# A change to a kernel

A Trainium2 kernel in raw Bass. Each change is traced through the code before it is run; then its result is given, and at the end why.

## The kernel

This version passes the check below. Parts that the changes do not touch are left out, as marked.

~~~python
from contextlib import ExitStack
import concourse.bass as bass
from concourse import mybir
P = 128
ALU = mybir.AluOpType
ACT = mybir.ActivationFunctionType
F32 = mybir.dt.float32
U32 = mybir.dt.uint32
AX_X = mybir.AxisListType.X
LN_EPS = 1e-5
MASK_ADD = -10000.0
NEG_HUGE = -3.0e38
# ... lines 13 to 16 left out
QBLK = 16
class Chain:
    def __init__(self, eng, sem, per_tile):
        self.eng, self.sem, self.per_tile = eng, sem, per_tile
    def begin(self, tile):
        self.base, self.n = tile * self.per_tile, 0
# ... lines 23 to 27 left out
    def end(self):
        assert self.n == self.per_tile, (self.n, self.per_tile)
def perceiver_layer(nc, x, ctx_1024, xw_q, xw_k, xw_v, xw_o, sw_q, sw_k, sw_v, sw_o, sb_o,
                    w_gate, w_up, w_down, out):
    B, SQ, D = x.shape
    SK = ctx_1024.shape[1]
    XI = xw_q.shape[1]
    F = w_gate.shape[0]
    H = 16
    XD, SD = XI // H, D // H
    N = B * SQ
    T = N // P
    BT = P // SQ
    KD = D // P
# ... lines 42 to 44 left out
    NB, FB = D // QBLK, F // QBLK
# ... lines 46 to 48 left out
    HT = P // SD
    with ExitStack() as ctx:
        def sb(name, shape, dt=F32):
            return ctx.enter_context(nc.sbuf_tensor(name, shape, dt))
        def sem(name):
            return ctx.enter_context(nc.semaphore(name))
        bank = [ctx.enter_context(nc.psum_tensor(f"bank{i}", [P, 512], F32)) for i in range(4)]
        bank45 = ctx.enter_context(nc.psum_tensor("bank45", [P, 2, 512], F32))
        bank67 = ctx.enter_context(nc.psum_tensor("bank67", [P, 2, 512], F32))
# ... lines 58 to 60 left out
        ident = sb("ident", [P, P])
# ... lines 62 to 65 left out
        swq, swk, swv, swo = (sb(n, [P, KD, D]) for n in ("swq", "swk", "swv", "swo"))
        bo_rows = sb("bo_rows", [P, D])
        wgT = sb("wgT", [P, KD, F])
        wuT = sb("wuT", [P, KD, F])
        wdT = sb("wdT", [P, FC, D])
        neg_half = sb("neg_half", [P, T])
        key_mask = sb("key_mask", [P, SK])
        causal = sb("causal", [P, SQ])
        head_rows = sb("head_rows", [P, HT])
        xall = sb("xall", [P, T, D])
        NBLK = 2 * FC * NB + KD * FB
        WB = -(-NBLK // T)
        WS = WB * QBLK
# ... lines 79 to 82 left out
        with ExitStack() as st1:
            def psb(name, shape, dt=F32):
                return st1.enter_context(nc.sbuf_tensor("x_" + name, shape, dt))
# ... lines 86 to 88 left out
            xn, c_now = psb("xn", [P, D]), psb("c_now", [P, D])
# ... lines 90 to 107 left out
            w_cur, w_pow = psb("w_cur", [P, WS]), psb("w_pow", [P, WS])
            w_xn = psb("w_xn", [P, WS])
            w_amax, w_scale, w_inv = psb("w_amax", [P, WB]), psb("w_scale", [P, WB]), psb("w_inv", [P, WB])
# ... lines 111 to 123 left out
            s_s, s_sh, s_e, s_p = sem("scores"), sem("shifted"), sem("exp_ready"), sem("probsT_ready")
# ... lines 125 to 135 left out
            with nc.Block() as block:
# ... lines 137 to 201 left out
                def _(pe):
# ... lines 203 to 224 left out
                    def scores(t):
                        pe.wait_ge(s_qc, t + 1)
                        pe.wait_ge(s_kc, t + 1)
                        for j in range(XP):
                            for b in range(BT):
                                last = nc.tensor.matmul(bank[0][b * SQ:(b + 1) * SQ, j * 2 * SQ:(j + 1) * 2 * SQ],
                                                        qT[:, j, b * SQ:(b + 1) * SQ],
                                                        kb[:, j, b].rearrange("p h k -> p (h k)"),
                                                        start=True, stop=True, tile_position=(0, b * SQ))
                        last.then_inc(s_s, 1)
                    def project_v(t):
                        for half in range(2):
                            for k in range(KD):
                                last = nc.tensor.matmul(bank45[:, half, :], xcT[:, KD + k, :],
                                                        xwv[:, k, half * 512:(half + 1) * 512],
                                                        start=(k == 0), stop=(k == KD - 1))
                        last.then_inc(s_v, 1)
# ... lines 242 to 250 left out
                    def output(t):
                        pe.wait_ge(s_oc, t + 1)
                        for j in range(XP):
                            last = nc.tensor.matmul(bank[1][:, 0:D], oT[:, j, :], xwo[:, j, :],
                                                    start=(j == 0), stop=(j == XP - 1))
                        last.then_inc(s_y, 1)
# ... lines 257 to 289 left out
                def _(act):
                    def turned(src):
                        return src.rearrange("p (k n) -> p k n", n=P)
# ... lines 293 to 298 left out
                    def exp(t):
                        act.wait_ge(s_sh, t + 1)
                        nc.scalar.activation(pr[:], pr[:], ACT.Exp).then_inc(s_e, 1)
                    def copy_v(t):
                        act.wait_ge(s_v, t + 1)
                        nc.scalar.copy(v[:].rearrange("p (a n) -> p a n", a=2), bank45[:]).then_inc(s_vc, 1)
# ... lines 305 to 320 left out
                def _(dve):
                    def tile_of(buf, t):
                        return buf[:, bass.ds(t, 1), :].rearrange("p o d -> p (o d)")
                    def normalise(t):
                        nc.vector.tensor_scalar(xn[:], tile_of(xall, t), mv[:, bass.ds(t, 1), 0:1].rearrange(
                            "p o e -> p (o e)"), rstd[:, bass.ds(t, 1)], ALU.subtract, ALU.mult)
                        nc.vector.tensor_copy(c_now[:], tile_of(crows, t)).then_inc(s_xn, 1)
                    def spread_k(t):
                        dve.wait_ge(s_k, t + 1)
                        for a in range(2):
                            for i in range(2):
                                rows = slice(i * XD, (i + 1) * XD)
                                last = nc.vector.tensor_copy(
                                    kb[rows, 4 * a:4 * a + 4, :, i, :].rearrange("p j b k -> p (j b) k"),
                                    bank[2 + a][rows, :].rearrange("p (n k) -> p n k", k=SQ))
                        last.then_inc(s_kc, 1)
                    def softmax_shift(t):
# ... lines 338 to 343 left out
                        nc.vector.tensor_tensor(pr[:], pr[:], pm[:].unsqueeze(2).to_broadcast([P, H, SQ]),
                                                ALU.subtract).then_inc(s_sh, 1)
# ... lines 346 to 353 left out
                    def softmax_divide(t):
                        dve.wait_ge(s_e, t + 1)
                        step(nc.vector.tensor_reduce(psum_[:], pr[:], AX_X, ALU.add))
                        step(nc.vector.reciprocal(pinv[:], psum_[:]))
                        step(nc.vector.tensor_tensor(pr[:], pr[:], pinv[:].unsqueeze(2).to_broadcast([P, H, SQ]),
                                                     ALU.mult))
                        for b in range(BT):
                            rows = slice(b * SQ, (b + 1) * SQ)
                            step(nc.vector.transpose(pT[rows, :, rows], pr[rows, :, :]))
                        dve.sem_inc(s_p, 1)
# ... lines 364 to 372 stand in the diff
                                                ALU.add).then_inc(s_x1, 1)
                    dve.sem_inc(s_x1, 1)
                    dve.sem_inc(s_slu, 1)
                    start = Chain(dve, s_ln, 2 * T + 2)
                    start.begin(0)
                    start(nc.vector.memset(q_top[:], 0.0))
                    dve.wait_ge(s_x, 16)
                    for t in range(T):
# ... lines 381 to 385 left out
                    dve.sem_inc(s_ve, 1)
                    dve.wait_ge(s_rstd, 1)
                    dve.wait_ge(s_c, 16 * BT)
# ... lines 389 to 397 left out
                    nc.vector.tensor_copy(reach[:], bank[1][:, 0:XP]).then_inc(s_dp, 1)
# ... lines 399 to 461 left out
        with ExitStack() as st1:
            def psb(name, shape, dt=F32):
                return st1.enter_context(nc.sbuf_tensor("g_" + name, shape, dt))
            xnT = psb("xnT_all", [P, KD, N])
            stats = psb("ln_stats", [P, T, 6])
            mv = psb("ln_mv", [P, T, 2])
            ve = psb("ln_ve", [P, T])
            rstd = psb("ln_rstd", [P, T])
            xn = psb("ln_xn", [P, 2, D])
# ... lines 471 to 484 left out
            sc = psb("scores", [P, 2, SK])
# ... lines 486 to 518 left out
            with nc.Block() as block:
# ... lines 520 to 543 left out
                def _(pe):
                    with failed(pe):
# ... lines 546 to 555 left out
                        with pe.Fori(0, B) as b:
# ... lines 557 to 589 left out
                            def scores(g):
                                for r in range(HG):
                                    h = g * HG + r
                                    last = nc.tensor.matmul(bank[1 + g % 2][r * SQ:(r + 1) * SQ, 0:SK], qz[:, h, :],
                                                            kT[:, h // 2, :], start=True, stop=True,
                                                            tile_position=(0, r * SQ))
                                last.then_inc(s_s, 1)
# ... lines 597 to 662 left out
                def _(dve):
                    with failed(dve):
# ... lines 665 to 673 left out
                        nc.vector.tensor_scalar(ve[:], mv[:, :, 1], LN_EPS, None, ALU.add).then_inc(s_ve, 1)
                        dve.wait_ge(s_rstd, 1)
                        for t in range(T):
                            if t >= 2:
                                dve.wait_ge(s_xt, t - 1)
                            nc.vector.tensor_scalar(xn[:, t % 2, :], xall[:, t, :], mv[:, t, 0:1], rstd[:, t:t + 1],
                                                    ALU.subtract, ALU.mult).then_inc(s_xn, 1)
# ... lines 681 to 684 left out
                        with dve.Fori(0, B) as b:
                            step.begin(b)
                            dve.wait_ge(s_q, b + 1)
                            for half in range(2):
                                rows = slice(half * XD, (half + 1) * XD)
                                nc.vector.tensor_copy(
                                    qz[rows, :, :].rearrange("p (j o) q -> p o j q", o=2)[:, half],
                                    bank[0][rows, 0:XP * SQ].rearrange("p (j q) -> p j q", j=XP)).then_inc(s_qc, 1)
                            for g in range(G):
# ... lines 694 to 701 left out
                                step(nc.vector.tensor_scalar(sc[:, g % 2, :], sc[:, g % 2, :], einv[:, g:g + 1], None,
                                                             ALU.mult))
                                dve.sem_inc(s_p, 1)
                            step.end()
                        dve.wait_ge(s_yl, 16)
                        nc.vector.tensor_tensor(xall[:].rearrange("p t d -> p (t d)"),
                                                xall[:].rearrange("p t d -> p (t d)"),
                                                xnT[:].rearrange("p k n -> p (k n)"), ALU.add).then_inc(s_x1, 1)
                        dve.wait_ge(s_x1, 1)
# ... lines 711 to 724 stand in the diff
            a_pT = psb("a_pT", [P, H, P])
            a_o = psb("a_o", [P, D])
            a_oT = psb("a_oT", [P, KD, P])
            a_res = psb("a_res", [P, D])
            f_stats, f_mv, f_ve, f_rstd = psb("f_stats", [P, 6]), psb("f_mv", [P, 4]), psb("f_ve", [P, 1]), \
                psb("f_rstd", [P, 1])
            f_xn = psb("f_xn", [P, D])
            f_pow = psb("f_pow", [P, F])
            f_amax, f_scale, f_inv = psb("f_amax", [P, FB]), psb("f_scale", [P, FB]), psb("f_inv", [P, FB])
            f_xq = psb("f_xq", [P, D])
            f_xqT = psb("f_xqT", [P, KD, P])
            f_th = psb("f_tanh", [P, F])
            f_h = psb("f_h", [P, F])
            f_hn = psb("f_hn", [P, F])
            f_hq = psb("f_hq", [P, F])
# ... lines 740 to 817 stand in the diff
                                last = nc.tensor.matmul(bank[2][b * SQ:(b + 1) * SQ, j * HT * SQ:(j + 1) * HT * SQ],
                                                        a_qT[:, j, b * SQ:(b + 1) * SQ],
# ... lines 820 to 972 stand in the diff
                            in1=causal[:].unsqueeze(1).to_broadcast([P, H, SQ]), op0=ALU.mult, op1=ALU.add))
# ... lines 974 to 1040 stand in the diff
    nc.vector.tensor_scalar(mv[:, 1:2], stats[:, 1:2], stats[:, 4:5], 0.5, ALU.subtract, ALU.mult)
# ... lines 1042 to 1059 stand in the diff
def kernel(**inputs):
    import numpy as _np
    import concourse.bacc as _bacc
    from concourse import mybir as _mybir
    from concourse.bass_utils import run_bass_kernel_spmd as _run
    nc = _bacc.Bacc("TRN2", target_bir_lowering=False, num_devices=1)
    arrays, args = {}, []
    for name in _INS:
        a = _np.ascontiguousarray(inputs[name])
# ... lines 1069 to 1077 left out
~~~

## The check

Each version is built for the chip and then run in the instruction-level simulator with its race detector on. The run must end, and the outputs must be finite and agree with the reference within bounds. A version can fail by a data race, a semaphore race, a deadlock, NaN or inf, wrong values, a read of memory that it has not written, or a refusal by the build. The simulator fills memory that was never written with NaN and refuses most reads of bytes that still belong to an earlier tile.

## Change 1, to the kernel above

~~~diff
--- before.py
+++ after.py
@@ -364,9 +364,11 @@
                     def weight_slice(t):
                         cols = w_raw[:, bass.ds(t * WS, WS)]
                         step(nc.vector.tensor_scalar(w_cur[:], cols, 1.0, None, ALU.mult))
-                        quantise(nc, step, w_cur[:].rearrange("p (n e) -> p n e", e=QBLK),
-                                 w_xn[:].rearrange("p (n e) -> p n e", e=QBLK), w_pow[:], w_amax[:], w_scale[:],
-                                 w_inv[:], WB, cols.rearrange("p (n e) -> p n e", e=QBLK), s_wq)
+                        w_blocks = w_xn[:].rearrange("p (n e) -> p n e", e=QBLK)
+                        scale_blocks(nc, step, w_cur[:].rearrange("p (n e) -> p n e", e=QBLK), w_blocks, w_amax[:],
+                                     w_scale[:], w_inv[:], WB)
+                        round_blocks(nc, step, w_blocks, w_pow[:], w_scale[:], WB,
+                                     cols.rearrange("p (n e) -> p n e", e=QBLK), s_wq)
                     def add_residual(t):
                         dve.wait_ge(s_y, t + 1)
                         nc.vector.tensor_tensor(tile_of(xall, t), bank[1][:, 0:D], tile_of(xall, t),
@@ -711,14 +713,15 @@
         with ExitStack() as st2:
             def psb(name, shape, dt=F32):
                 return st2.enter_context(nc.sbuf_tensor(name, shape, dt))
-            a_stats, a_mv, a_ve, a_rstd = psb("a_stats", [P, 6]), psb("a_mv", [P, 4]), psb("a_ve", [P, 1]), \
-                psb("a_rstd", [P, 1])
-            a_xn = psb("a_xn", [P, D])
-            a_xnT = psb("a_xnT", [P, KD, P])
+            n_stats, n_mv, n_ve, n_rstd = psb("n_stats", [P, 6]), psb("n_mv", [P, 4]), psb("n_ve", [P, 1]), \
+                psb("n_rstd", [P, 1])
+            n_xn = psb("n_xn", [P, D])
+            n_xnT = psb("n_xnT", [P, KD, P])
             a_qT = psb("a_qT", [P, KD, P])
             a_kb = psb("a_kblocks", [P, KD, BT, HT, SQ])
             a_v = psb("a_v", [P, D])
             a_s = psb("a_s", [P, H, SQ])
+            a_sT = psb("a_sT", [P, H, SQ])
             a_m = psb("a_m", [P, H])
             a_sum = psb("a_sum", [P, H])
             a_inv = psb("a_inv", [P, H])
@@ -740,78 +743,65 @@
             f_hqT = psb("f_hqT", [P, FC, P])
             f_out = psb("f_out", [P, D])
             s_clear = sem("pads_cleared")
-            s_a = sem("a_dve_steps")
-            s_a_ve, s_a_rstd, s_a_xn = sem("a_var_ready"), sem("a_rstd_ready"), sem("a_xn_ready")
-            s_a_xt, s_a_xc = sem("a_xn_turned"), sem("a_xnT_ready")
-            s_a_k, s_a_kb = sem("a_k_projected"), sem("a_kblocks_ready")
-            s_a_q, s_a_qc = sem("a_q_projected"), sem("a_qT_ready")
+            s_n, s_a, s_f = sem("n_dve_steps"), sem("a_dve_steps"), sem("f_dve_steps")
+            s_n_ve, s_n_rstd, s_n_xn = sem("n_var_ready"), sem("n_rstd_ready"), sem("n_xn_ready")
+            s_n_xt, s_n_xc = sem("n_xn_turned"), sem("n_xnT_ready")
+            s_a_k0, s_a_kb0 = sem("a_k0_projected"), sem("a_kblocks0_ready")
+            s_a_qk, s_a_qc, s_a_kb1 = sem("a_q_k1_projected"), sem("a_qT_ready"), sem("a_kblocks1_ready")
             s_a_v, s_a_vc = sem("a_v_projected"), sem("a_v_ready")
             s_a_s, s_a_sh, s_a_e = sem("a_scores"), sem("a_shifted"), sem("a_exp_ready")
-            s_a_p = sem("a_probsT_ready")
+            s_a_st, s_a_pd, s_a_pa = sem("a_exp_turned"), sem("a_probsT_dve_ready"), sem("a_probsT_act_ready")
             s_a_o, s_a_oc = sem("a_out"), sem("a_out_ready")
             s_a_ot, s_a_otc = sem("a_out_turned"), sem("a_outT_ready")
             s_a_y, s_a_res, s_x2 = sem("a_y_projected"), sem("a_residual_ready"), sem("x2_ready")
-            s_f = sem("f_dve_steps")
             s_f_ve, s_f_rstd = sem("f_var_ready"), sem("f_rstd_ready")
             s_f_xq, s_f_xt, s_f_xc = sem("f_xq_ready"), sem("f_xq_turned"), sem("f_xqT_ready")
-            s_f_g, s_f_u, s_f_th = sem("f_gate"), sem("f_up"), sem("f_tanh_ready")
+            s_f_g, s_f_u, s_f_th, s_f_h = sem("f_gate"), sem("f_up"), sem("f_tanh_ready"), sem("f_hidden_ready")
             s_f_hq, s_f_ht, s_f_hc = sem("f_hq_ready"), sem("f_hq_turned"), sem("f_hqT_ready")
             s_f_d, s_f_out, s_stored = sem("f_down"), sem("f_out_ready"), sem("out_stored")
-            A_STEPS, F_STEPS = 9 + BT, 4 + 8 + 2 + 8
-            def tiles(eng, attention, feed_forward):
-                attention(0, None)
-                with eng.Fori(1, T) as t:
-                    attention(t, t - 1)
-                feed_forward(T - 1)
+            N_STEPS, A_STEPS, F_STEPS = 3, 5, 3 + 1 + 8 + 1 + 8
+            def steps(eng, step):
+                step(-1, False, True, False, False)
+                step(0, True, True, False, False)
+                step(1, True, True, True, False)
+                with eng.Fori(2, T - 1) as t:
+                    step(t, True, True, True, True)
+                step(T - 1, True, False, True, True)
+                step(T, False, False, True, True)
+                step(T + 1, False, False, False, True)
             with nc.Block() as block:
                 @block.sync
                 def _(sp):
                     sp.sem_inc(s_stored, 16)
                     with sp.Fori(0, T) as t:
-                        sp.wait_ge(s_f_out, t + 2)
+                        sp.wait_ge(s_f_out, t + 1)
                         sp.dma_start(out_dram[:, bass.ds(t, 1), :].rearrange("p o d -> p (o d)"),
                                      f_out[:]).then_inc(s_stored, 16)
                     sp.wait_ge(s_stored, 16 * T + 16)
                 @block.gpsimd
                 def _(pool):
-                    def a_ln(t):
-                        pool.wait_ge(s_a_ve, t + 1)
-                        nc.gpsimd.tensor_tensor(a_rstd[:], a_ve[:], neg_half[:, 0:1], ALU.pow).then_inc(s_a_rstd, 1)
-                        pool.wait_ge(s_x2, t)
+                    def root(ve, rstd, ready, done, t):
+                        pool.wait_ge(ready, t + 1)
+                        nc.gpsimd.tensor_tensor(rstd[:], ve[:], neg_half[:, 0:1], ALU.pow).then_inc(done, 1)
+                    def residual(t):
+                        pool.wait_ge(s_a_sh, t + 1)
                         nc.gpsimd.tensor_tensor(a_res[:], xall[:, bass.ds(t, 1), :].rearrange("p o d -> p (o d)"),
                                                 bo_rows[:], ALU.add).then_inc(s_a_res, 1)
-                    def f_ln(t):
-                        pool.wait_ge(s_f_ve, t + 1)
-                        nc.gpsimd.tensor_tensor(f_rstd[:], f_ve[:], neg_half[:, 0:1], ALU.pow).then_inc(s_f_rstd, 1)
-                    a_ln(0)
-                    with pool.Fori(1, T) as t:
-                        a_ln(t)
-                        f_ln(t - 1)
-                    f_ln(T - 1)
+                    def step(t, attend, project, gate, down):
+                        if gate:
+                            root(f_ve, f_rstd, s_f_ve, s_f_rstd, t - 1)
+                        if project:
+                            root(n_ve, n_rstd, s_n_ve, s_n_rstd, t + 1)
+                        if attend:
+                            pool.wait_ge(s_clear, 2)
+                            residual(t)
+                    steps(pool, step)
                 @block.tensor
                 def _(pe):
                     pe.wait_ge(s_clear, 2)
-                    def a_turn_x(t):
-                        pe.wait_ge(s_a_xn, t + 1)
-                        for k in range(KD):
-                            last = nc.tensor.transpose(bank[0][:, k * P:(k + 1) * P], a_xn[:, k * P:(k + 1) * P],
-                                                       ident[:])
-                        last.then_inc(s_a_xt, 1)
-                    def a_project(t):
-                        pe.wait_ge(s_a_xc, t + 1)
-                        for w, dst, done in ((swk, bank[2], s_a_k), (swq, bank[1], s_a_q)):
-                            for j in range(KD):
-                                for k in range(KD):
-                                    last = nc.tensor.matmul(dst[:, j * P:(j + 1) * P], w[:, k, j * P:(j + 1) * P],
-                                                            a_xnT[:, k, :], start=(k == 0), stop=(k == KD - 1))
-                            last.then_inc(done, 1)
-                        pe.wait_ge(s_x2, t)
-                        for k in range(KD):
-                            last = nc.tensor.matmul(bank[3][:, 0:D], a_xnT[:, k, :], swv[:, k, :],
-                                                    start=(k == 0), stop=(k == KD - 1))
-                        last.then_inc(s_a_v, 1)
-                    def a_scores(t):
-                        pe.wait_ge(s_a_kb, t + 1)
+                    def scores(t):
+                        pe.wait_ge(s_a_kb0, t + 1)
+                        pe.wait_ge(s_a_kb1, t + 1)
                         pe.wait_ge(s_a_qc, t + 1)
                         for j in range(KD):
                             for b in range(BT):
@@ -820,153 +810,186 @@
                                                         a_kb[:, j, b].rearrange("p h k -> p (h k)"),
                                                         start=True, stop=True, tile_position=(0, b * SQ))
                         last.then_inc(s_a_s, 1)
-                    def a_values(t):
-                        pe.wait_ge(s_a_p, t + 1)
-                        pe.wait_ge(s_a_vc, t + 1)
-                        for h in range(H):
-                            last = nc.tensor.matmul(bank[1][:, h * SD:(h + 1) * SD], a_pT[:, h, :],
-                                                    a_v[:, h * SD:(h + 1) * SD], start=True, stop=True)
-                        last.then_inc(s_a_o, 1)
-                    def a_turn_o(t):
-                        pe.wait_ge(s_a_oc, t + 1)
-                        for k in range(KD):
-                            last = nc.tensor.transpose(bank[0][:, k * P:(k + 1) * P], a_o[:, k * P:(k + 1) * P],
-                                                       ident[:])
-                        last.then_inc(s_a_ot, 1)
-                    def a_output(t):
-                        pe.wait_ge(s_a_otc, t + 1)
-                        for k in range(KD):
-                            last = nc.tensor.matmul(bank[3][:, 0:D], a_oT[:, k, :], swo[:, k, :],
-                                                    start=(k == 0), stop=(k == KD - 1))
-                        last.then_inc(s_a_y, 1)
-                    def f_turn_x(t):
-                        pe.wait_ge(s_f_xq, t + 1)
-                        for k in range(KD):
-                            last = nc.tensor.transpose(bank45[:, 0, k * P:(k + 1) * P], f_xq[:, k * P:(k + 1) * P],
-                                                       ident[:])
-                        last.then_inc(s_f_xt, 1)
-                    def f_gate_up(t):
-                        pe.wait_ge(s_f_xc, t + 1)
-                        for w, dst, done in ((wgT, bank45, s_f_g), (wuT, bank67, s_f_u)):
-                            if dst is bank67:
-                                pe.wait_ge(s_f_out, t + 1)
-                            for k in range(KD):
-                                for c0, c1 in ((0, 512), (512, F)):
-                                    last = nc.tensor.matmul(dst[:, c0 // 512, 0:c1 - c0], f_xqT[:, k, :],
-                                                            w[:, k, c0:c1], start=(k == 0), stop=(k == KD - 1))
-                            last.then_inc(done, 1)
-                    def f_turn_h(t):
+                    def turn_h(t):
                         pe.wait_ge(s_f_hq, t + 1)
                         for c in range(FC):
                             m = P if c < FC - 1 else FR
                             last = nc.tensor.transpose(bank45[0:m, c // 4, (c % 4) * P:(c % 4 + 1) * P],
                                                        f_hq[:, c * P:c * P + m], ident[:])
                         last.then_inc(s_f_ht, 1)
-                    def f_down(t):
+                    def turn_xn(t):
+                        pe.wait_ge(s_n_xn, t + 1)
+                        for k in range(KD):
+                            last = nc.tensor.transpose(bank[0][:, k * P:(k + 1) * P], n_xn[:, k * P:(k + 1) * P],
+                                                       ident[:])
+                        last.then_inc(s_n_xt, 1)
+                    def down_product(t, shifted):
                         pe.wait_ge(s_f_hc, t + 1)
+                        if shifted is not None:
+                            pe.wait_ge(s_a_sh, shifted)
                         for c in range(FC):
-                            last = nc.tensor.matmul(bank67[:, 0, 0:D], f_hqT[:, c, :], wdT[:, c, :],
+                            last = nc.tensor.matmul(bank[2][:, 0:D], f_hqT[:, c, :], wdT[:, c, :],
                                                     start=(c == 0), stop=(c == FC - 1))
                         last.then_inc(s_f_d, 1)
-                    def both(t, f):
-                        a_turn_x(t)
-                        a_project(t)
-                        if f is not None:
-                            f_turn_x(f)
-                        a_scores(t)
-                        if f is not None:
-                            f_gate_up(f)
-                        a_values(t)
-                        a_turn_o(t)
-                        a_output(t)
-                        if f is not None:
-                            f_turn_h(f)
-                            f_down(f)
-                    def tail(f):
-                        f_turn_x(f)
-                        f_gate_up(f)
-                        f_turn_h(f)
-                        f_down(f)
-                    tiles(pe, both, tail)
+                    def turn_xq(t):
+                        pe.wait_ge(s_f_xq, t + 1)
+                        for k in range(KD):
+                            last = nc.tensor.transpose(bank67[:, 1, k * P:(k + 1) * P], f_xq[:, k * P:(k + 1) * P],
+                                                       ident[:])
+                        last.then_inc(s_f_xt, 1)
+                    def gate_up(t):
+                        pe.wait_ge(s_f_xc, t + 1)
+                        for w, dst, done in ((wgT, bank45, s_f_g), (wuT, bank67, s_f_u)):
+                            for k in range(KD):
+                                for c0, c1 in ((0, 512), (512, F)):
+                                    last = nc.tensor.matmul(dst[:, c0 // 512, 0:c1 - c0], f_xqT[:, k, :],
+                                                            w[:, k, c0:c1], start=(k == 0), stop=(k == KD - 1))
+                            last.then_inc(done, 1)
+                    def values(t):
+                        pe.wait_ge(s_a_vc, t + 1)
+                        pe.wait_ge(s_a_pd, t + 1)
+                        pe.wait_ge(s_a_pa, t + 1)
+                        for h in range(H):
+                            last = nc.tensor.matmul(bank[1][:, h * SD:(h + 1) * SD], a_pT[:, h, :],
+                                                    a_v[:, h * SD:(h + 1) * SD], start=True, stop=True)
+                        last.then_inc(s_a_o, 1)
+                    def project_qk(t, added):
+                        pe.wait_ge(s_n_xc, t + 1)
+                        if added is not None:
+                            pe.wait_ge(s_f_out, added)
+                        for w, j, dst in ((swk, 0, bank[2][:, 0:P]), (swq, 0, bank[3][:, 0:P]),
+                                          (swq, 1, bank[3][:, P:2 * P]), (swk, 1, bank[3][:, 2 * P:3 * P])):
+                            for k in range(KD):
+                                last = nc.tensor.matmul(dst, w[:, k, j * P:(j + 1) * P], n_xnT[:, k, :],
+                                                        start=(k == 0), stop=(k == KD - 1))
+                            if w is swk:
+                                last.then_inc(s_a_qk if j else s_a_k0, 1)
+                    def project_v(t, hidden):
+                        if hidden is not None:
+                            pe.wait_ge(s_f_h, hidden)
+                        for k in range(KD):
+                            last = nc.tensor.matmul(bank67[:, 1, D:2 * D], n_xnT[:, k, :], swv[:, k, :],
+                                                    start=(k == 0), stop=(k == KD - 1))
+                        last.then_inc(s_a_v, 1)
+                    def turn_o(t):
+                        pe.wait_ge(s_a_oc, t + 1)
+                        for k in range(KD):
+                            last = nc.tensor.transpose(bank[0][:, k * P:(k + 1) * P], a_o[:, k * P:(k + 1) * P],
+                                                       ident[:])
+                        last.then_inc(s_a_ot, 1)
+                    def output(t):
+                        pe.wait_ge(s_a_otc, t + 1)
+                        for k in range(KD):
+                            last = nc.tensor.matmul(bank[1][:, 0:D], a_oT[:, k, :], swo[:, k, :],
+                                                    start=(k == 0), stop=(k == KD - 1))
+                        last.then_inc(s_a_y, 1)
+                    def step(t, attend, project, gate, down):
+                        if attend:
+                            scores(t)
+                        if down:
+                            turn_h(t - 2)
+                        if project:
+                            turn_xn(t + 1)
+                        if down:
+                            down_product(t - 2, t + 1 if attend else None)
+                        if gate:
+                            turn_xq(t - 1)
+                            gate_up(t - 1)
+                        if attend:
+                            pe.wait_ge(s_x2, t + 1)
+                            values(t)
+                        if project:
+                            project_qk(t + 1, t - 1 if down else None)
+                        if attend:
+                            turn_o(t)
+                        if project:
+                            project_v(t + 1, t if gate else None)
+                        if attend:
+                            output(t)
+                    steps(pe, step)
                 @block.scalar
                 def _(act):
                     act.wait_ge(s_clear, 2)
                     def turned(src, n):
                         return src.rearrange("p (k n) -> p k n", n=P)[:, 0:n, :]
-                    def a_copy_x(t):
-                        act.wait_ge(s_a_xt, t + 1)
-                        nc.scalar.copy(a_xnT[:], turned(bank[0][:, :], KD)).then_inc(s_a_xc, 1)
-                    def a_copy_qv(t):
-                        act.wait_ge(s_a_q, t + 1)
-                        nc.scalar.copy(a_qT[:], turned(bank[1][:, :], KD)).then_inc(s_a_qc, 1)
-                        act.wait_ge(s_a_v, t + 1)
-                        nc.scalar.copy(a_v[:], bank[3][:, 0:D]).then_inc(s_a_vc, 1)
-                    def a_exp(t):
-                        act.wait_ge(s_a_sh, t + 1)
-                        nc.scalar.activation(a_s[:], a_s[:], ACT.Exp).then_inc(s_a_e, 1)
-                    def a_copy_o(t):
-                        act.wait_ge(s_a_o, t + 1)
-                        nc.scalar.copy(a_o[:], bank[1][:, 0:D]).then_inc(s_a_oc, 1)
-                    def a_copy_oT(t):
-                        act.wait_ge(s_a_ot, t + 1)
-                        nc.scalar.copy(a_oT[:], turned(bank[0][:, :], KD)).then_inc(s_a_otc, 1)
-                    def f_copy_x(t):
-                        act.wait_ge(s_f_xt, t + 1)
-                        nc.scalar.copy(f_xqT[:], turned(bank45[:, 0, :], KD)).then_inc(s_f_xc, 1)
-                    def f_tanh(t):
-                        act.wait_ge(s_f_g, t + 1)
-                        nc.scalar.activation(f_th[:], bank45[:].rearrange("p a n -> p (a n)")[:, 0:F], ACT.Tanh,
-                                             scale=0.5).then_inc(s_f_th, 1)
-                    def f_copy_h(t):
+                    def copy_h(t):
                         act.wait_ge(s_f_ht, t + 1)
                         src = bank45[:].rearrange("p a (c n) -> p (a c) n", n=P)
                         nc.scalar.copy(f_hqT[0:FR, FC - 1, :], src[0:FR, FC - 1, :])
                         nc.scalar.copy(f_hqT[:, 0:FC - 1, :], src[:, 0:FC - 1, :]).then_inc(s_f_hc, 1)
-                    def both(t, f):
-                        a_copy_x(t)
-                        a_copy_qv(t)
-                        if f is not None:
-                            f_copy_x(f)
-                        a_exp(t)
-                        if f is not None:
-                            f_tanh(f)
-                        a_copy_o(t)
-                        a_copy_oT(t)
-                        if f is not None:
-                            f_copy_h(f)
-                    def tail(f):
-                        f_copy_x(f)
-                        f_tanh(f)
-                        f_copy_h(f)
-                    tiles(act, both, tail)
+                    def copy_xn(t):
+                        act.wait_ge(s_n_xt, t + 1)
+                        nc.scalar.copy(n_xnT[:], turned(bank[0][:, :], KD)).then_inc(s_n_xc, 1)
+                    def exp(t):
+                        act.wait_ge(s_a_sh, t + 1)
+                        nc.scalar.activation(a_s[:], a_s[:], ACT.Exp).then_inc(s_a_e, 1)
+                    def copy_xq(t):
+                        act.wait_ge(s_f_xt, t + 1)
+                        nc.scalar.copy(f_xqT[:], turned(bank67[:, 1, :], KD)).then_inc(s_f_xc, 1)
+                    def scatter(t):
+                        act.wait_ge(s_a_st, t + 1)
+                        for b in (2, 3):
+                            rows = slice(b * SQ, (b + 1) * SQ)
+                            last = nc.scalar.copy(a_pT[rows, :, rows], a_sT[rows, :, :])
+                        last.then_inc(s_a_pa, 1)
+                    def tanh(t):
+                        act.wait_ge(s_f_g, t + 1)
+                        nc.scalar.activation(f_th[:], bank45[:].rearrange("p a n -> p (a n)")[:, 0:F], ACT.Tanh,
+                                             scale=0.5).then_inc(s_f_th, 1)
+                    def copy_qk(t):
+                        act.wait_ge(s_a_qk, t + 1)
+                        nc.scalar.copy(a_qT[:], turned(bank[3][:, :], KD)).then_inc(s_a_qc, 1)
+                        for h in range(HT):
+                            last = nc.scalar.activation(a_kb[:, 1, :, h, :],
+                                                        bank[3][:, 2 * P:3 * P].rearrange("p (b k) -> p b k", b=BT),
+                                                        ACT.Copy, scale=head_rows[:, h:h + 1])
+                        last.then_inc(s_a_kb1, 1)
+                    def copy_v(t):
+                        act.wait_ge(s_a_v, t + 1)
+                        nc.scalar.copy(a_v[:], bank67[:, 1, D:2 * D]).then_inc(s_a_vc, 1)
+                    def copy_oT(t):
+                        act.wait_ge(s_a_ot, t + 1)
+                        nc.scalar.copy(a_oT[:], turned(bank[0][:, :], KD)).then_inc(s_a_otc, 1)
+                    def step(t, attend, project, gate, down):
+                        if down:
+                            copy_h(t - 2)
+                        if project:
+                            copy_xn(t + 1)
+                        if attend:
+                            exp(t)
+                        if gate:
+                            copy_xq(t - 1)
+                        if attend:
+                            scatter(t)
+                        if gate:
+                            tanh(t - 1)
+                        if project:
+                            copy_qk(t + 1)
+                        if attend:
+                            copy_oT(t)
+                        if project:
+                            copy_v(t + 1)
+                    steps(act, step)
                 @block.vector
                 def _(dve):
-                    dve.sem_inc(s_f_out, 1)
                     nc.vector.memset(a_pT[:], 0.0).then_inc(s_clear, 1)
                     nc.vector.memset(f_hqT[:], 0.0).then_inc(s_clear, 1)
+                    dve.sem_inc(s_x2, 1)
                     dve.wait_ge(s_clear, 2)
+                    n_step = Chain(dve, s_n, N_STEPS)
                     a_step = Chain(dve, s_a, A_STEPS)
                     f_step = Chain(dve, s_f, F_STEPS)
                     def tile_of(t):
                         return xall[:, bass.ds(t, 1), :].rearrange("p o d -> p (o d)")
-                    def a_norm(t):
+                    def blocks(a):
+                        return a.rearrange("p (n e) -> p n e", e=QBLK)
+                    def statistics(t, chain, stats, mv, ve, done):
+                        chain.begin(t)
+                        chain(nc.vector.bn_stats(stats[:], tile_of(t)))
+                        variance(nc, chain, stats, mv)
+                        nc.vector.tensor_scalar(ve[:], mv[:, 3:4], LN_EPS, None, ALU.add).then_inc(done, 1)
+                    def shift(t):
                         a_step.begin(t)
-                        a_step(nc.vector.bn_stats(a_stats[:], tile_of(t)))
-                        variance(nc, a_step, a_stats, a_mv)
-                        nc.vector.tensor_scalar(a_ve[:], a_mv[:, 3:4], LN_EPS, None, ALU.add).then_inc(s_a_ve, 1)
-                        dve.wait_ge(s_a_rstd, t + 1)
-                        nc.vector.tensor_scalar(a_xn[:], tile_of(t), a_mv[:, 0:1], a_rstd[:], ALU.subtract,
-                                                ALU.mult).then_inc(s_a_xn, 1)
-                    def a_spread_k(t):
-                        dve.wait_ge(s_a_k, t + 1)
-                        for j in range(KD):
-                            last = nc.vector.tensor_tensor(
-                                a_kb[:, j],
-                                bank[2][:, j * P:(j + 1) * P].rearrange("p (b k) -> p b k", b=BT).unsqueeze(2)
-                                .to_broadcast([P, BT, HT, SQ]),
-                                head_rows[:].unsqueeze(1).unsqueeze(3).to_broadcast([P, BT, HT, SQ]), ALU.mult)
-                        last.then_inc(s_a_kb, 1)
-                    def a_softmax(t):
                         dve.wait_ge(s_a_s, t + 1)
                         a_step(nc.vector.scalar_tensor_tensor(
                             out=a_s[:], in0=bank[2][:].rearrange("p (h k) -> p h k", h=H), scalar=D ** -0.5,
@@ -974,67 +997,96 @@
                         a_step(nc.vector.tensor_reduce(a_m[:], a_s[:], AX_X, ALU.max))
                         nc.vector.tensor_tensor(a_s[:], a_s[:], a_m[:].unsqueeze(2).to_broadcast([P, H, SQ]),
                                                 ALU.subtract).then_inc(s_a_sh, 1)
-                    def a_normalise(t):
-                        dve.wait_ge(s_a_e, t + 1)
-                        a_step(nc.vector.tensor_reduce(a_sum[:], a_s[:], AX_X, ALU.add))
-                        a_step(nc.vector.reciprocal(a_inv[:], a_sum[:]))
-                        a_step(nc.vector.tensor_tensor(a_s[:], a_s[:],
-                                                       a_inv[:].unsqueeze(2).to_broadcast([P, H, SQ]), ALU.mult))
-                        for b in range(BT):
-                            rows = slice(b * SQ, (b + 1) * SQ)
-                            a_step(nc.vector.transpose(a_pT[rows, :, rows], a_s[rows, :, :]))
-                        dve.sem_inc(s_a_p, 1)
-                    def a_add(t):
-                        dve.wait_ge(s_a_y, t + 1)
-                        dve.wait_ge(s_a_res, t + 1)
-                        a_step(nc.vector.tensor_tensor(tile_of(t), bank[3][:, 0:D], a_res[:], ALU.add))
-                        dve.sem_inc(s_x2, 1)
-                        a_step.end()
-                    def f_norm(t):
-                        f_step.begin(t)
-                        f_step(nc.vector.bn_stats(f_stats[:], tile_of(t)))
-                        variance(nc, f_step, f_stats, f_mv)
-                        nc.vector.tensor_scalar(f_ve[:], f_mv[:, 3:4], LN_EPS, None, ALU.add).then_inc(s_f_ve, 1)
+                    def normalise_f(t):
                         dve.wait_ge(s_f_rstd, t + 1)
                         f_step(nc.vector.tensor_scalar(f_xn[:], tile_of(t), f_mv[:, 0:1], f_rstd[:], ALU.subtract,
                                                        ALU.mult))
-                        xv = f_xn[:].rearrange("p (n e) -> p n e", e=QBLK)
-                        quantise(nc, f_step, xv, xv, f_pow[:, 0:D], f_amax[:, 0:NB], f_scale[:, 0:NB],
-                                 f_inv[:, 0:NB], NB, f_xq[:].rearrange("p (n e) -> p n e", e=QBLK), s_f_xq)
-                    def f_hidden(t):
+                        xv = blocks(f_xn[:])
+                        scale_blocks(nc, f_step, xv, xv, f_amax[:, 0:NB], f_scale[:, 0:NB], f_inv[:, 0:NB], NB)
+                        round_blocks(nc, f_step, xv, f_pow[:, 0:D], f_scale[:, 0:NB], NB, blocks(f_xq[:]), s_f_xq)
+                    def normalise_n(t):
+                        dve.wait_ge(s_n_rstd, t + 1)
+                        nc.vector.tensor_scalar(n_xn[:], tile_of(t), n_mv[:, 0:1], n_rstd[:], ALU.subtract,
+                                                ALU.mult).then_inc(s_n_xn, 1)
+                    def sums(t):
+                        dve.wait_ge(s_a_e, t + 1)
+                        nc.vector.transpose(a_sT[:], a_s[:]).then_inc(s_a_st, 1)
+                        a_step(nc.vector.tensor_reduce(a_sum[:], a_s[:], AX_X, ALU.add))
+                        dve.wait_ge(s_a_st, t + 1)
+                        for b in (0, 1):
+                            rows = slice(b * SQ, (b + 1) * SQ)
+                            last = nc.vector.tensor_copy(a_pT[rows, :, rows], a_sT[rows, :, :])
+                        last.then_inc(s_a_pd, 1)
+                        a_step(nc.vector.reciprocal(a_inv[:], a_sum[:]))
+                    def add_out(t):
+                        dve.wait_ge(s_f_d, t + 1)
+                        dve.wait_ge(s_stored, 16 * t + 16)
+                        nc.vector.tensor_tensor(f_out[:], bank[2][:, 0:D], tile_of(t), ALU.add).then_inc(s_f_out, 1)
+                    def hidden(t):
                         dve.wait_ge(s_f_th, t + 1)
                         f_step(nc.vector.scalar_tensor_tensor(
                             out=f_h[:], in0=f_th[:], scalar=1.0,
                             in1=bank45[:].rearrange("p a n -> p (a n)")[:, 0:F], op0=ALU.add, op1=ALU.mult))
                         dve.wait_ge(s_f_u, t + 1)
-                        f_step(nc.vector.scalar_tensor_tensor(
+                        nc.vector.scalar_tensor_tensor(
                             out=f_h[:], in0=f_h[:], scalar=0.5,
-                            in1=bank67[:].rearrange("p a n -> p (a n)")[:, 0:F], op0=ALU.mult, op1=ALU.mult))
-                        quantise(nc, f_step, f_h[:].rearrange("p (n e) -> p n e", e=QBLK),
-                                 f_hn[:].rearrange("p (n e) -> p n e", e=QBLK), f_pow[:], f_amax[:], f_scale[:],
-                                 f_inv[:], FB, f_hq[:].rearrange("p (n e) -> p n e", e=QBLK), s_f_hq)
+                            in1=bank67[:].rearrange("p a n -> p (a n)")[:, 0:F], op0=ALU.mult,
+                            op1=ALU.mult).then_inc(s_f_h, 1)
+                    def divide(t):
+                        dve.wait_ge(s_a_o, t + 1)
+                        nc.vector.tensor_tensor(a_o[:].rearrange("p (h d) -> p h d", h=H),
+                                                bank[1][:, 0:D].rearrange("p (h d) -> p h d", h=H),
+                                                a_inv[:].unsqueeze(2).to_broadcast([P, H, SD]),
+                                                ALU.mult).then_inc(s_a_oc, 1)
+                    def scale_h(t):
+                        dve.wait_ge(s_f_h, t + 1)
+                        scale_blocks(nc, f_step, blocks(f_h[:]), blocks(f_hn[:]), f_amax[:], f_scale[:], f_inv[:], FB)
+                    def spread_k(t):
+                        dve.wait_ge(s_a_k0, t + 1)
+                        nc.vector.tensor_tensor(
+                            a_kb[:, 0],
+                            bank[2][:, 0:P].rearrange("p (b k) -> p b k", b=BT).unsqueeze(2)
+                            .to_broadcast([P, BT, HT, SQ]),
+                            head_rows[:].unsqueeze(1).unsqueeze(3).to_broadcast([P, BT, HT, SQ]),
+                            ALU.mult).then_inc(s_a_kb0, 1)
+                    def add_y(t):
+                        dve.wait_ge(s_a_y, t + 1)
+                        dve.wait_ge(s_a_res, t + 1)
+                        a_step(nc.vector.tensor_tensor(tile_of(t), bank[1][:, 0:D], a_res[:], ALU.add))
+                        dve.sem_inc(s_x2, 1)
+                        a_step.end()
+                    def round_h(t):
+                        round_blocks(nc, f_step, blocks(f_hn[:]), f_pow[:], f_scale[:], FB, blocks(f_hq[:]), s_f_hq)
                         f_step.end()
-                    def f_add(t):
-                        dve.wait_ge(s_f_d, t + 1)
-                        dve.wait_ge(s_stored, 16 * t + 16)
-                        nc.vector.tensor_tensor(f_out[:], bank67[:, 0, 0:D], tile_of(t), ALU.add).then_inc(s_f_out, 1)
-                    def both(t, f):
-                        a_norm(t)
-                        if f is not None:
-                            f_norm(f)
-                        a_spread_k(t)
-                        a_softmax(t)
-                        a_normalise(t)
-                        if f is not None:
-                            f_hidden(f)
-                        a_add(t)
-                        if f is not None:
-                            f_add(f)
-                    def tail(f):
-                        f_norm(f)
-                        f_hidden(f)
-                        f_add(f)
-                    tiles(dve, both, tail)
+                    def step(t, attend, project, gate, down):
+                        if attend:
+                            shift(t)
+                        if gate:
+                            statistics(t - 1, f_step, f_stats, f_mv, f_ve, s_f_ve)
+                        if project:
+                            statistics(t + 1, n_step, n_stats, n_mv, n_ve, s_n_ve)
+                            n_step.end()
+                        if gate:
+                            normalise_f(t - 1)
+                        if project:
+                            normalise_n(t + 1)
+                        if attend:
+                            sums(t)
+                        if down:
+                            add_out(t - 2)
+                        if gate:
+                            hidden(t - 1)
+                        if attend:
+                            divide(t)
+                        if gate:
+                            scale_h(t - 1)
+                        if project:
+                            spread_k(t + 1)
+                        if attend:
+                            add_y(t)
+                        if gate:
+                            round_h(t - 1)
+                    steps(dve, step)
 def variance(nc, step, stats, mv):
     n = 256
     nc.vector.tensor_scalar(mv[:, 0:1], stats[:, 1:2], stats[:, 4:5], 0.5, ALU.add, ALU.mult)
@@ -1042,18 +1094,18 @@
     step(nc.vector.tensor_scalar(mv[:, 2:3], stats[:, 2:3], stats[:, 5:6], 1.0 / n, ALU.add, ALU.mult))
     step(nc.vector.scalar_tensor_tensor(out=mv[:, 3:4], in0=mv[:, 1:2], scalar=mv[:, 1:2], in1=mv[:, 2:3],
                                         op0=ALU.mult, op1=ALU.add))
-def quantise(nc, step, w, xn, p2, amax, scale, inv, nb, out, done):
-    wide = [P, nb, QBLK]
-    flat = xn.rearrange("p n e -> p (n e)")
+def scale_blocks(nc, step, w, xn, amax, scale, inv, nb):
     step(nc.vector.tensor_reduce(amax, w, AX_X, ALU.max, apply_absolute_value=True))
     step(nc.vector.tensor_scalar(scale, amax, 1.0 / 6.0, 1e-12, ALU.mult, ALU.max))
     step(nc.vector.reciprocal(inv, scale))
-    step(nc.vector.tensor_tensor(xn, w, inv.unsqueeze(2).to_broadcast(wide), ALU.mult))
+    step(nc.vector.tensor_tensor(xn, w, inv.unsqueeze(2).to_broadcast([P, nb, QBLK]), ALU.mult))
+def round_blocks(nc, step, xn, p2, scale, nb, out, done):
+    flat = xn.rearrange("p n e -> p (n e)")
     step(nc.vector.tensor_scalar(p2.bitcast(U32), flat.bitcast(U32), EXPONENT_BITS, None, ALU.bitwise_and))
     step(nc.vector.tensor_scalar(p2, p2, 1.0, ROUND_MAGIC, ALU.max, ALU.mult))
     step(nc.vector.scalar_tensor_tensor(out=flat, in0=flat, scalar=BELOW_ONE, in1=p2, op0=ALU.mult, op1=ALU.add))
     step(nc.vector.tensor_tensor(flat, flat, p2, ALU.subtract))
-    nc.vector.tensor_tensor(out, xn, scale.unsqueeze(2).to_broadcast(wide), ALU.mult).then_inc(done, 1)
+    nc.vector.tensor_tensor(out, xn, scale.unsqueeze(2).to_broadcast([P, nb, QBLK]), ALU.mult).then_inc(done, 1)
 _INS = ['x', 'ctx_1024', 'L0_xattn_w_q', 'L0_xattn_w_k', 'L0_xattn_w_v', 'L0_xattn_w_o', 'L0_attn_Wq', 'L0_attn_Wk',
         'L0_attn_Wv', 'L0_attn_Wo', 'L0_attn_bo', 'L0_ffn_w_gate', 'L0_ffn_w_up', 'L0_ffn_w_down']
 _OUTS = [((64, 32, 256), 'float32')]
~~~

### Trace

1. The hunks in order.
 - `weight_slice`: one `quantise` call becomes `scale_blocks` plus `round_blocks`, on `w_cur`, `w_xn`, `w_pow`, `w_scale`.
 - Buffers: `a_stats`…`a_xnT` become `n_*`, and `a_sT` [P,16,32] is new (2 KiB a partition).
 - Semaphores: about five more, new step totals 3/5/21, and `steps` from -1 to T+1.
 - Sync/Pool: `s_f_out` thresholds, `root`, `residual`.
 - PE: new order and new uses of banks 0 to 3, `bank45`, `bank67`.
 - ACT: `scatter` into `a_pT`, `copy_qk` writing half of `a_kb`, `copy_v` from `bank67[:, 1, D:2 * D]`.
 - DVE: new order, one full transpose, division after the value product.
 - `quantise` is split in two.

2. Sizes. The output (64,32,256) gives N=2048, T=16, BT=4, KD=2, H=16, SD=16, HT=8. F is not printed, but two banks bound it at 1024. The growth of 2 KiB is small and the total cannot be formed. Around 44 semaphores in this phase sit under the 256 on the core, of which some are reserved, though the other phases are not all shown.

3. Chain totals. `scale_blocks` has four steps; `round_blocks` has four plus an unstepped final write with `done`. `weight_slice` is therefore unchanged at 1+8. N: `bn_stats` plus two in `variance` = 3. A: two in `shift`, two in `sums`, one in `add_y` = 5. F: 3+1+8+1+8 = 21. Each chain begins and ends inside one trip, so a register base never leaks out of the loop.

4. Trips. -1 projects tile 0; 0 attends 0 and projects 1; 1 attends 1, projects 2, gates 0; 2..14 do all; 15 attends, gates 14, downs 13; 16 gates 15, downs 14; 17 downs 15. Every tile gets each stage once.

5. Can a trip deadlock? Middle trip t: `scores(t)` needs kb0, kb1 and qc from trip t-1. DVE `shift(t)` follows, then statistics; Pool answers `s_f_ve` then `s_n_ve` in the same order. `turn_xn` needs `normalise_n`, which precedes `sums`. ACT does `copy_h`, `copy_xn`, `exp`, so `sums` is fed. `gate_up` needs `copy_xq`, after `exp`. `values` needs `s_x2 >= t+1`: one initial increment plus t from `add_y`. `project_qk` needs `s_f_out >= t-1`, met by `add_out(t-2)`, which DVE runs before `hidden`. `divide` waits for `values`, `add_y` for `output`. Every arrow points forward.

6. Store. `add_out(0)` waits for `s_stored` 16, the initial increment; `add_out(1)` for 32, after the first store. The sync queue waits for `s_f_out` t+1, consistent with the removed initial increment.

7. Softmax. `nc.vector.transpose(a_sT[:], a_s[:])` transposes 32×32 blocks, as the Trainium skill's VectorE page describes, so row block b holds [k,h,q]. DVE copies b=0,1 and ACT copies b=2,3 into the diagonal blocks; the memsets, ordered by `s_clear`, supply the zeros. `values` yields unnormalised sums, and `divide` multiplies by `a_inv[q,h]`. The algebra holds.

8. Is `a_sT` overwritten under `scatter(t-1)`? `sums(t)` waits for `exp(t)`, which follows `scatter(t-1)` on ACT's strict FIFO. For `a_pT`, `scatter(t)` follows `exp(t)`, which needs `shift(t)`, after `divide(t-1)` waited for `values(t-1)`. Ordered.

9. `a_kb[:, 1]` is written by ACT Copy with `scale=head_rows[:, h:h + 1]`, a [P,1] pointer scale, legal for ACTIVATE. Shapes [P,4,32] match, and `scores` waits on both `s_a_kb0` and `s_a_kb1`. `a_qT` and `a_v` are rewritten only after later PE work has signalled, and matmuls complete in program order.

10. Other buffers. `n_xn`: `normalise_n(t+1)` follows `shift(t)`, hence PE past `turn_xn(t)`. `f_hq`: `round_h(t-1)` follows `add_y(t)`, or in trip 16 `add_out(14)`, both past `turn_h`. `a_res`: Pool waits for `s_a_sh` t+1, after the stepped `add_y(t-1)`. `f_th`: `tanh(t-1)` needs `gate_up(t-1)`, which needs `normalise_f(t-1)`, after `hidden(t-2)`.

11. Banks 0 to 3. Bank 0: `turn_o` follows `project_qk`'s `s_n_xc` wait; `turn_xn` follows `output`'s `s_a_otc` wait. Bank 1: `s_x2`, then `s_a_oc` through `turn_o`. Bank 2: `down_product` waits for `s_a_sh` t+1, `project_qk` for `s_f_out`, `scores` for kb0; in trips 16 and 17 `turn_h` waits for `round_h`, which DVE issues after the preceding `add_out`. Bank 3: `scores` has waited for both ACT readers. `bank45`: `turn_h` follows `round_h`; `gate_up` follows `s_f_hc` in `down_product`.

12. `bank67[:, 1]` carries `turn_xq` (columns 0–255), up (0 to F-512) and v (256–511). `project_v` waits for `s_f_h` t, so `hidden(t-1)` has read. What orders `copy_v(t)` of trip t-1 before `turn_xq(t-1)` of trip t? From trip 2, `down_product` waits for `s_f_hc`, raised by a `copy_h` behind `copy_v(t)` on ACT.

13. Trip 1 has no `down`. `turn_xq(0)` waits only for `s_f_xq` 1, from DVE after `shift(1)` and Pool's root. `scores(1)` proves `copy_qk(1)`, and `output(0)` proves `copy_oT(0)`, but ACT runs `copy_v(1)` after both. No semaphore proves `copy_v(1)` done. The columns are disjoint (256–511 against 0–255), so no bytes clash; the bank is shared.

14. How close in time? `project_v(1)` finishes before `output(0)`, so ACT's `copy_v(1)`, next after `copy_oT(0)`, does not wait for `output(0)`. PE must run `output(0)` and `scores(1)`, DVE must run `add_y(0)`, the last stage of its trip 0, and then three steps of `shift(1)`, two statistics chains, a Pool root and nine quantising steps precede `turn_xq(0)`. One 256-column copy ends far earlier, so an actual collision is not expected; only a detector judging whole banks by semaphore order alone would object. `gate_up(0)`, which can reach those columns if F exceeds 768, waits for `copy_xq(0)`, behind `copy_v(1)` on ACT.

15. Weighing: arithmetic, counts and byte hazards close. The riskiest access is `turn_xq(0)` beside `copy_v(1)` in one bank: different columns, widely separated in time, and ordered from trip 2 by `pe.wait_ge(s_f_hc, t + 1)`. A pass is the likelier forecast, with a bank race as the alternative.

Verdict before the run: it passes the check (chance of passing: 62 in 100).

### Result

The version failed with a data race.

~~~text
PsumBankConflict: PSUM bank conflict (core 0): PE WRITE(bank67) and the earlier Activation READ(bank67) both use PSUM bank 7, partitions 0-31, and nothing orders them: the earlier instruction is Activation instruction #118 and engine PE is only synchronized with Activation instructions through #117.
Prior Instruction I-2075 : ACT TensorCopy wait:S[a_v_projected]>=2 out=[dt.float32@a_v_set:[[256, 128], [1, 256]]] in=[dt.float32@bank67_set+768:[[1024, 128], [1, 256]]]  update:S[a_v_ready]++1
Current Instruction I-1792 :  PE Matmult wait:S[f_xq_ready]>=1 out=[dt.float32@bank67_set+512:[[1024, 128], [1, 128]]] in=[dt.float32@ident_set:[[128, 128], [1, 128]], dt.float32@f_xq_set:[[256, 128], [1, 128]]] start_tensor_calc=True stop_tensor_calc=True is_transpose=True tile_size=(128, 128) tile_position=(0, 0) 
~~~

## Trying a fix

Step 13 found this: the PE write into bank 7 waiting for `f_xq_ready` 1 is `turn_xq(0)`, and Activation #118 is `copy_v(1)`, reading `bank67_set+768`. One repair is to make PE wait for `s_a_vc` before `turn_xq`; trip T must not expect a further count.

~~~diff
--- before.py
+++ after.py
@@ -894,4 +894,6 @@
                             down_product(t - 2, t + 1 if attend else None)
                         if gate:
+                            if attend:
+                                pe.wait_ge(s_a_vc, t + 1)
                             turn_xq(t - 1)
                             gate_up(t - 1)
~~~

`copy_v(t)` runs in trip t-1 and brings `s_a_vc` to t+1, so the wait orders that read before `turn_xq(t - 1)`. Its producers, `project_v(t)` and the ACT copy, stand earlier, so no cycle arises. Trip T has `attend` false and skips a count of T+1 that never comes. Other shared banks trace as ordered; a hidden second bank or buffer fault remains the main risk, and a pass is likelier. Chance of passing: 85 in 100.

The patched version passed the check.

The pass confirms that ordering `copy_v(1)` before `turn_xq(0)` clears the reported conflict; the patched version was not run on a chip. This is a cure by a real semaphore order. It gives up the possible overlap of the two in trip 1. From trip 2 `s_f_hc` orders them already, and from trip 1 on the same wait in `values` now repeats the new one. The code shows no other place to mend.

## Why change 1 failed

The PSUM page of the Trainium skill decides the case: two engines may not use one bank and quadrant at the same time, whatever the columns. Before the change v went to `bank[3]` and the transpose to `bank45[:, 0, :]`, so the two shared no bank. An overlap on a chip would raise `PSUM_COLLISION`, and the colliding read would mostly return wrong data, but much work lies between the two here, so whether a run would ever overlap is unclear (not run).

The trace in hindsight. Steps 12 and 13 found the pair, the trip and the missing wait: "No semaphore proves `copy_v(1)` done." The error is step 15's forecast of a pass. Step 14's "an actual collision is not expected" is an estimate of time that no run here tests, and step 15 let it stand for an order, although the check runs a race detector and counts a data race as a failure. Comparing ACT's trip order (`copy_oT`, then `copy_v`) with PE's waits before `turn_xq(0)` settled it.

Step 14's last claim, that `gate_up(0)` is safe behind `copy_xq(0)`, holds by ACT order. The patched version's pass showed no second fault.

To carry over. When stages of a software pipeline on different engines share a PSUM bank and quadrant, check in every trip, and above all in the first and last ones, where conditional stages are missing, that a semaphore wait, direct or through a chain, proves the other engine's last access there done; disjoint columns and a long gap are not an order.
